# A change to a kernel

A Trainium2 kernel in raw Bass. Each change is traced through the code before it is run; then its result is given, and at the end why.

## The inputs

From the reference program:

~~~python
kernel_name = 'mk_early_fusion_d1_tok_img768_r4_7822e2'
~~~

The reference program's inputs, by name, type and shape:

~~~text
x: float32 [32, 3, 224, 224]
txt: float32 [32, 128, 192]
L0_tok_W_lin: float32 [192, 768]
L0_tok_b_lin: float32 [192]
L0_tok_cls_token: float32 [1, 192]
L0_attn_qkv_w: float32 [3, 192, 192]
L0_attn_c_proj_w: float32 [192, 192]
L0_ffn_shared_gate: float32 [192, 384]
L0_ffn_shared_up: float32 [192, 384]
L0_ffn_shared_down: float32 [384, 192]
L0_ffn_routed_gate: float32 [3, 192, 384]
L0_ffn_routed_up: float32 [3, 192, 384]
L0_ffn_routed_down: float32 [3, 384, 192]
L0_ffn_router_w: float32 [192, 3]
L0_ffn_routing_bias: float32 [3]
~~~

## The kernel

This version passes the check below. Parts that the changes do not touch are left out, as marked.

~~~python
from contextlib import ExitStack
import concourse.bass as bass
from concourse import mybir
F32 = mybir.dt.float32
F32R = mybir.dt.float32r
I32 = mybir.dt.int32
ALU = mybir.AluOpType
ACT = mybir.ActivationFunctionType
AX_X = mybir.AxisListType.X
BATCH, CHANNELS, IMAGE = 32, 3, 224
GRID = 14
PATCH = IMAGE // GRID
PATCH_DIM = CHANNELS * PATCH * PATCH
PATCHES = GRID * GRID
TXT, DIM = 128, 192
HEADS, HEAD_DIM = 12, 16
EXPERTS, INNER = 3, 384
FFNS = EXPERTS + 1
TOKENS = 1 + PATCHES + TXT
LN_EPS, RMS_EPS, ATTN_SCALE = 1e-5, 1.1920928955078125e-07, 0.12
RSQRT_MAGIC = 0x5F3759DF
RSQRT_STEPS = 11
P = 128
KT = PATCH_DIM // P
TILES = 3
# ... lines 26 to 28 left out
COLS = COLS0 + 2 * P
TILE_AT = [0, COLS0, COLS0 + P]
TILE_COLS = [COLS0, P, P]
QK = 2 * DIM
REST = DIM - P
WIDE = DIM + REST
PAIRS = HEADS // 2
GROUP = 4
GROUPS = HEADS // GROUP
SLOT = 32
P_COLS = COLS + 3 * P
W_QKV, W_PROJ, W_FFN = 0, 3 * DIM, 4 * DIM
W_ROUTER = W_FFN + FFNS * 2 * INNER
R_COLS = EXPERTS + EXPERTS % 2
W_ALL = W_ROUTER + R_COLS
CHUNKS = INNER // P
UNITS = FFNS * CHUNKS
PE_ORDER = """
# ... lines 47 to 49 left out
score_a5 value1 gate5 score_b5 norm1_turn0 up5 gate6 norm1_turn1 up6 down2 gate7 value2 up7
y_to_rows0 y_to_rows1 y_to_rows2 gate8 up8 project_qk0 y_to_cols0 y_to_cols1 down3 project_qk1
project_qk2 down4 project_y gate9 up9 gate10 down5 up10 project_v gate11 up11 norm2_turn0
norm2_turn1 down6 router down7
""".split()
ACT_ORDER = """
q_keep0 residual q_keep1 tanh0 q_keep2 tanh1 q_keep3 q_keep4 q_keep5 exp_a0 exp_b0 tanh2 exp_a1
exp_b1 tanh3 exp_b2 exp_a2 exp_b3 exp_a3 norm1_apply tanh4 exp_a4 y_keep0 exp_b4 exp_a5 tanh5
y_keep1 tanh6 exp_b5 tanh7 norm1_hi0 norm1_hi1 y_keep2 tanh8 y_hi0 y_hi1 square tanh9 tanh10
norm2_apply tanh11 v_keep0 v_keep1 norm2_hi0 norm2_hi1 qk_hi0 qk_hi1 lo_copy0 lo_copy1 router_exp
""".split()
DVE_ORDER = """
k_keep0 gate0 k_keep1 k_keep2 up0 k_keep3 k_keep4 gate1 up1 k_keep5 gate2 h0 norm1_stats0 up2
norm1_stats1 norm1_stats2 norm1_newton0 norm1_newton1 norm1_newton2 norm1_newton3 norm1_newton4
norm1_newton5 norm1_newton6 norm1_newton7 norm1_newton8 gate3 sum0 norm1_newton9 norm1_newton10
norm1_newton11 up3 gate4 sum1 up4 gate5 up5 gate6 up6 sum2 norm1_lo0 norm1_lo1 gate7 up7 y_rows
gate8 up8 y_lo0 y_lo1 sum3 rms_sum0 sum4 rms_sum1 h1 rms_newton0 norm2_stats0 rms_newton1
norm2_stats1 rms_newton2 norm2_stats2 gate9 norm2_newton0 norm2_newton1 norm2_newton2 rms_newton3
norm2_newton3 norm2_newton4 rms_newton4 norm2_newton5 norm2_newton6 norm2_newton7 rms_newton5
norm2_newton8 up9 norm2_newton9 rms_newton6 norm2_newton10 sum5 norm2_newton11 gate10 rms_newton7
rotate0 rms_newton8 up10 rotate1 rms_newton9 gate11 rms_newton10 up11 rotate2 norm2_lo0 norm2_lo1
sum6 lo_part0 lo_part1 router_bias_add sum7 router_pick0 router_pick1 router_pick2 router_pick3
router_pick4 router_pick5 router_pick6 router_pick7
""".split()
def named(step):
    name = step.rstrip("0123456789")
    return (name, int(step[len(name):] or 0)) if name != "h" else (step, 0)
class Signal:
    def __init__(self, sem, per_batch):
        self.sem, self.per_batch = sem, per_batch
    def at(self, batch, count):
        return self.per_batch * batch + count
def later(batch):
    return not (isinstance(batch, int) and batch == 0)
def build(nc, xp, txt, w_tok, bias, cls, w_a, w_b, w_down, b_router, rot_cos, rot_sin,
          mask0, mask1, identity, out):
    with ExitStack() as ctx:
        def sb(name, shape, dt=F32):
            return ctx.enter_context(nc.sbuf_tensor(name, shape, dt))
        def signal(name, per_batch):
            return Signal(ctx.enter_context(nc.semaphore(name)), per_batch)
        ident = sb("ident", [P, P])
        ident_r = sb("ident_r", [P, P], F32R)
        bias_rows = sb("bias_rows", [P, DIM])
        router_bias = sb("router_bias", [P, EXPERTS])
        cos_t = sb("cos_t", [P, TILES, HEAD_DIM])
        sin_t = sb("sin_t", [P, TILES, HEAD_DIM // 2])
        causal0 = sb("causal0", [REAL0, COLS0])
        causal1 = sb("causal1", [P, P])
# ... lines 99 to 104 left out
        h0 = sb("h0", [P, TILES, DIM])
# ... lines 106 to 117 left out
        residual = sb("residual", [P, TILES, DIM])
# ... lines 119 to 123 left out
        y_rows = sb("y_rows", [P, TILES, WIDE])
# ... lines 125 to 129 left out
        x_n2 = sb("x_n2", [P, TILES, WIDE])
        xt2 = sb("xt2", [P, 4, COLS], F32R)
        logit = sb("logit", [P, TILES, EXPERTS])
        route = sb("route", [P, 8, TILES, EXPERTS])
# ... lines 134 to 137 left out
        ps = ctx.enter_context(nc.psum_tensor("ps", [P, 8, 512], F32))
        GATE, UP, DOWN = 5, 6, 7
        s_const = ctx.enter_context(nc.semaphore("constants_loaded"))
        RAW = 4
        s_raw = [ctx.enter_context(nc.semaphore(f"raw_weights_{j}_loaded")) for j in range(RAW)]
        s_down = ctx.enter_context(nc.semaphore("raw_down_loaded"))
        s_split = ctx.enter_context(nc.semaphore("weights_split"))
        s_clear = ctx.enter_context(nc.semaphore("buffers_cleared"))
        s_halve = ctx.enter_context(nc.semaphore("down_halved"))
# ... lines 147 to 161 left out
        gate_done = signal("gate_done", UNITS)
        up_done = signal("up_done", UNITS)
        down_done = signal("down_done", 2 * FFNS)
        router_done = signal("router_done", 1)
        res_kept = signal("res_kept", 1)
        n1_applied = signal("n1_applied", 1)
        xt_hi = signal("xt_hi", 2)
# ... lines 169 to 177 left out
        n2_applied = signal("n2_applied", 1)
        xt2_hi = signal("xt2_hi", 2)
        tanh_done = signal("tanh_done", UNITS)
        exp_logit = signal("exp_logit", 1)
# ... lines 182 to 193 left out
        h1_ready = signal("h1_ready", 1)
        n2_ready = signal("n2_ready", 1)
        xt2_lo = signal("xt2_lo", 2)
        logit_ready = signal("logit_ready", 1)
        gate_used = signal("gate_used", UNITS)
        h_ready = signal("h_ready", UNITS)
        summed = signal("summed", 2 * FFNS)
        chain1 = signal("chain1", 3 + RSQRT_STEPS + 2 + RSQRT_STEPS)
        chain2 = signal("chain2", 1 + 3 + RSQRT_STEPS + 8)
        def shaped(view, dims, offset=0):
            return bass.AP(view.tensor, view.offset + offset, [list(view.ap[0]), *dims])
        def f32(view):
            return view.bitcast(F32)
        def hi_lo(a, part):
            first, step = ((0, 2), (0, 3))[a] if part == 0 else ((1, 2), (1, 1))[a]
            return shaped(qk_split[a][:], [[4 * HEAD_DIM, TILES * HEADS], [step * HEAD_DIM, 2], [1, HEAD_DIM]],
                          first * HEAD_DIM)
# ... lines 211 to 215 left out
        def turns(engine, turn):
            turn(-1, True, False, False)
            turn(0, True, True, False)
            turn(1, True, True, True)
            with engine.Fori(2, BATCH - 1) as i:
                turn(i, True, True, True)
            turn(BATCH - 1, False, True, True)
            turn(BATCH, False, False, True)
        @block.sync
        def _(sp):
            sp.dma_start(w_tok_s[:], w_tok).then_inc(s_const, 16)
            sp.dma_start(x_s[:], xp[0]).then_inc(x_loaded.sem, 16)
            sp.dma_start(bias_rows[:], bias.partition_broadcast(P)).then_inc(s_const, 16)
            sp.wait_ge(s_clear, 1)
            sp.dma_start(h0[REAL0 - 1:REAL0, 0, :], cls).then_inc(s_const, 16)
            sp.dma_start(h0[:, 2, :], txt[0]).then_inc(txt_loaded.sem, 16)
            sp.dma_start(ident[:], identity).then_inc(s_const, 16)
            sp.dma_start(cos_t[:], rot_cos).then_inc(s_const, 16)
            sp.dma_start(sin_t[:], rot_sin).then_inc(s_const, 16)
            sp.dma_start(causal0[:], mask0).then_inc(s_const, 16)
            sp.dma_start(causal1[:], mask1).then_inc(s_const, 16)
            sp.dma_start(router_bias[:], b_router.partition_broadcast(P)).then_inc(s_const, 16)
            for j in range(RAW):
                if j >= 2:
                    sp.wait_ge(s_split, 4 * (j - 1))
                sp.dma_start(raw_a[j], w_a[:, j * piece:(j + 1) * piece]).then_inc(s_raw[j], 16)
                sp.dma_start(raw_b[j], w_b[:, j * piece:(j + 1) * piece]).then_inc(s_raw[j], 16)
            sp.dma_start(w_down_s[:], w_down).then_inc(s_down, 16)
            def turn(i, s1, s2, s3):
                b1, b2, b3 = i + 1, i, i - 1
                if s1 and s2:
                    sp.wait_ge(res_kept.sem, res_kept.at(b2, 1))
                    sp.wait_ge(n1_applied.sem, n1_applied.at(b2, 1))
                    sp.dma_start(h0[:, 2, :], txt[b1]).then_inc(txt_loaded.sem, 16)
                if s1 and not (isinstance(i, int) and b1 + 1 >= BATCH):
                    sp.wait_ge(embedded.sem, embedded.at(b1, 2))
                    sp.dma_start(x_s[:], xp[b1 + 1]).then_inc(x_loaded.sem, 16)
                if s3:
                    sp.wait_ge(summed.sem, summed.at(b3, 2 * FFNS))
                    sp.dma_start(out[b3, 1:REAL0, :], o[0:PATCHES0, 0, :]).then_inc(stored.sem, 16)
                    sp.dma_start(out[b3, 0:1, :], o[PATCHES0:REAL0, 0, :]).then_inc(stored.sem, 16)
                    sp.dma_start(out[b3, REAL0:REAL0 + P, :], o[:, 1, :]).then_inc(stored.sem, 16)
                    sp.dma_start(out[b3, REAL0 + P:TOKENS, :], o[:, 2, :]).then_inc(stored.sem, 16)
            turn(-1, True, False, False)
            turn(0, True, True, False)
            turn(1, True, True, True)
            with sp.Fori(2, BATCH - 2) as i:
                turn(i, True, True, True)
            turn(BATCH - 2, True, True, True)
            turn(BATCH - 1, False, True, True)
            turn(BATCH, False, False, True)
            sp.wait_ge(stored.sem, stored.at(BATCH - 1, 64))
        @block.tensor
        def _(pe):
            def mm(dst, lhs, rhs, first, last):
                return nc.tensor.matmul(dst, lhs, rhs, start=first, stop=last)
            def turned(dst, src):
                return nc.tensor.transpose(dst, src, ident[0:src.shape[0], 0:src.shape[0]])
            def tile_cols(t):
                return slice(TILE_AT[t], TILE_AT[t] + TILE_COLS[t])
            def row_cols(t):
                return slice(TILE_AT[t], TILE_AT[t] + P)
            def split_by_rows(dst, act_t, cols, w0, w1):
                w = slice(w0, w1)
                mm(dst, act_t[:, 0, cols], wa_hi[:, w], True, False)
                mm(dst, act_t[:, 0, cols], wa_lo[:, w], False, False)
                mm(dst, act_t[:, 1, cols], wa_hi[:, w], False, False)
                mm(dst, act_t[:, 2, cols], wb[:, w], False, False)
                return mm(dst, act_t[:, 3, cols], wb[:, w], False, True)
            def split_by_cols(dst, act_t, w0):
                w = slice(w0, w0 + P)
                mm(dst, wa_hi[:, w], act_t[:, 0, :], True, False)
                mm(dst, wa_hi[:, w], act_t[:, 1, :], False, False)
                mm(dst, wa_lo[:, w], act_t[:, 0, :], False, False)
                mm(dst, wb[:, w], act_t[:, 2, :], False, False)
                return mm(dst, wb[:, w], act_t[:, 3, :], False, True)
            def turn_rows(half, rows, bank, done):
                for t in range(TILES):
                    last = turned(ps[:, bank + half, tile_cols(t)], rows[0:TILE_COLS[t], t, half * P:half * P + P])
                last.then_inc(done.sem, 1)
            def qk_turn(n, b):
                m, bank = n // 2, n % 4
                if n == 0:
                    pe.wait_ge(qk_hi.sem, qk_hi.at(b, 2))
                    pe.wait_ge(lo_copied.sem, lo_copied.at(b, 2))
                    if later(b):
                        pe.wait_ge(xt2_hi.sem, xt2_hi.at(b - 1, 2))
                        pe.wait_ge(xt2_lo.sem, xt2_lo.at(b - 1, 2))
                if n >= 4:
                    kept = kt_kept if n % 2 else qt_kept
# ... lines 306 to 312 left out
            def embed(t, b, s2):
                if t == 0:
                    pe.wait_ge(x_loaded.sem, x_loaded.at(b, 16))
                    if s2 and later(b - 1):
                        pe.wait_ge(logit_ready.sem, logit_ready.at(b - 2, 1))
                n = [PATCHES0, P][t]
                at = [0, PATCHES0][t]
                for j in range(KT):
                    last = mm(ps[0:n, 4, t * DIM:(t + 1) * DIM], x_s[:, j, at:at + n], w_tok_s[:, j, :], j == 0, j == KT - 1)
                last.then_inc(embedded.sem, 1)
# ... lines 323 to 343 left out
            def value(g, b, s1):
                if g == 0:
                    pe.wait_ge(v_kept.sem, v_kept.at(b, 2))
                    if s1:
                        pe.wait_ge(h0_ready.sem, h0_ready.at(b + 1, 2))
                    else:
                        pe.wait_ge(logit_ready.sem, logit_ready.at(b - 1, 1))
                else:
                    pe.wait_ge(y_kept.sem, y_kept.at(b, g))
                pe.wait_ge(masked_a.sem, masked_a.at(b, 2 * g + 2))
# ... lines 354 to 373 left out
            def project_qk(t, b, s2):
                if t == 0:
                    pe.wait_ge(xt_hi.sem, xt_hi.at(b, 2))
                    pe.wait_ge(xt_lo.sem, xt_lo.at(b, 2))
                    if s2:
                        pe.wait_ge(y_ready.sem, y_ready.at(b - 1, 1))
                split_by_rows(ps[:, t, 0:QK], xt, row_cols(t), W_QKV, W_QKV + QK).then_inc(qk_done.sem, 1)
            def project_v(b, s2):
                if s2:
                    if later(b):
                        pe.wait_ge(h1_ready.sem, h1_ready.at(b - 1, 1))
                for t in range(TILES):
                    last = split_by_rows(ps[:, 3 + t // 2, (t % 2) * DIM:(t % 2 + 1) * DIM], xt, row_cols(t),
                                         W_QKV + QK, W_QKV + 3 * DIM)
                    if t:
                        last.then_inc(v_done.sem, 1)
            def project_y(b):
                pe.wait_ge(yt_hi.sem, yt_hi.at(b, 2))
                pe.wait_ge(yt_lo.sem, yt_lo.at(b, 2))
                for t in range(TILES):
                    last = split_by_rows(ps[:, 3 + t // 2, (t % 2) * DIM:(t % 2 + 1) * DIM], yt, row_cols(t),
                                         W_PROJ, W_PROJ + DIM)
                    if t:
                        last.then_inc(proj_done.sem, 1)
            def router(b):
                pe.wait_ge(xt2_hi.sem, xt2_hi.at(b, 2))
                pe.wait_ge(xt2_lo.sem, xt2_lo.at(b, 2))
                for t in range(TILES):
                    last = split_by_rows(ps[:, 4, t * R_COLS:(t + 1) * R_COLS], xt2, row_cols(t), W_ROUTER, W_ALL)
                last.then_inc(router_done.sem, 1)
            def gate(k, b):
                if k == 0:
                    pe.wait_ge(xt2_hi.sem, xt2_hi.at(b, 2))
                    pe.wait_ge(xt2_lo.sem, xt2_lo.at(b, 2))
                if k or later(b):
                    pe.wait_ge(gate_used.sem, gate_used.at(b, k))
                w = W_FFN + (k // CHUNKS) * 2 * INNER + (k % CHUNKS) * P
                split_by_cols(ps[:, GATE, 0:COLS], xt2, w).then_inc(gate_done.sem, 1)
            def up(k, b):
                if k == 0:
                    pe.wait_ge(xt2_hi.sem, xt2_hi.at(b, 2))
                    pe.wait_ge(xt2_lo.sem, xt2_lo.at(b, 2))
                if k or later(b):
                    pe.wait_ge(h_ready.sem, h_ready.at(b, k))
                w = W_FFN + (k // CHUNKS) * 2 * INNER + (k % CHUNKS) * P + INNER
                split_by_cols(ps[:, UP, 0:COLS], xt2, w).then_inc(up_done.sem, 1)
            def down(n, b):
                e = n // 2
                if n % 2 == 0:
                    pe.wait_ge(h_ready.sem, h_ready.at(b, CHUNKS * (e + 1)))
                if n or later(b):
                    pe.wait_ge(summed.sem, summed.at(b, n))
                for t in ([0, 1] if n % 2 == 0 else [2]):
                    for c in range(CHUNKS):
                        last = mm(ps[:, DOWN, (t % 2) * DIM:(t % 2 + 1) * DIM], ht[:, e % 2, c, row_cols(t)],
                                  w_down_s[:, CHUNKS * e + c, :], c == 0, c == CHUNKS - 1)
                last.then_inc(down_done.sem, 1)
            def turn(i, s1, s2, s3):
                b1, b2, b3 = i + 1, i, i - 1
                for name in PE_ORDER:
                    step, k = named(name)
                    if step == "qk_turn" and s2:
                        qk_turn(k, b2)
                    if step == "embed" and s1:
                        embed(k, b1, s2)
                    if step == "score_a" and s2:
                        score_a(k, b2)
                    if step == "score_b" and s2:
                        score_b(k, b2)
                    if step == "value" and s2:
                        value(k, b2, s1)
                    if step == "norm1_turn" and s1:
                        pe.wait_ge(n1_applied.sem, n1_applied.at(b1, 1))
                        if s2:
                            pe.wait_ge(exp0_done.sem, exp0_done.at(b2, PAIRS))
                        turn_rows(k, x_n, 0, n1_turned)
                    if step == "y_to_rows" and s2:
                        y_to_rows(k, b2, s1)
                    if step == "y_to_cols" and s2:
                        pe.wait_ge(y_ready.sem, y_ready.at(b2, 1))
                        turn_rows(k, y_rows, 3, yt_turned)
                    if step == "project_y" and s2:
                        project_y(b2)
                    if step == "project_qk" and s1:
                        project_qk(k, b1, s2)
                    if step == "project_v" and s1:
                        project_v(b1, s2)
                    if step == "router" and s2:
                        router(b2)
                    if step == "norm2_turn" and s2:
                        pe.wait_ge(n2_applied.sem, n2_applied.at(b2, 1))
                        if s1:
                            pe.wait_ge(v_kept.sem, v_kept.at(b1, 2))
                        turn_rows(k, x_n2, 3, n2_turned)
                    if step == "gate" and s3:
                        gate(k, b3)
                    if step == "up" and s3:
                        up(k, b3)
                    if step == "down" and s3:
                        down(k, b3)
            pe.wait_ge(s_const, 16 * 9)
            pe.wait_ge(s_split, 4 * RAW)
            pe.wait_ge(s_halve, 2)
            turns(pe, turn)
        @block.scalar
        def _(act):
            def copy(dst, src):
                return nc.scalar.activation(dst, src, ACT.Copy)
            def apply_norm(dst, src, coef):
                for t in range(TILES):
                    for a, z in ((0, 0), (P, REST)):
                        last = nc.scalar.activation(dst[:, t, a + z:DIM + z], src[:, t, a:DIM], ACT.Identity,
                                                    bias=coef[:, 3, t:t + 1], scale=coef[:, 0, t:t + 1])
                return last
            def turn(i, s1, s2, s3):
                b1, b2, b3 = i + 1, i, i - 1
                for name in ACT_ORDER:
                    step, k = named(name)
                    if step == "residual" and s2:
                        act.wait_ge(h0_ready.sem, h0_ready.at(b2, 2))
                        act.wait_ge(txt_loaded.sem, txt_loaded.at(b2, 16))
                        if later(b2):
                            act.wait_ge(h1_ready.sem, h1_ready.at(b2 - 1, 1))
                        copy(residual[:], h0[:]).then_inc(res_kept.sem, 1)
                    if step == "norm1_apply" and s1:
                        act.wait_ge(n1_ready.sem, n1_ready.at(b1, 1))
                        if later(b1):
                            act.wait_ge(n1_turned.sem, n1_turned.at(b1 - 1, 2))
                        apply_norm(x_n, h0, rstd).then_inc(n1_applied.sem, 1)
                    if step == "norm1_hi" and s1:
                        if later(b1):
# ... lines 505 to 560 left out
                    if step == "norm2_apply" and s2:
                        act.wait_ge(n2_ready.sem, n2_ready.at(b2, 1))
                        if later(b2):
                            act.wait_ge(n2_turned.sem, n2_turned.at(b2 - 1, 2))
                        apply_norm(x_n2, h1, rstd2).then_inc(n2_applied.sem, 1)
                    if step == "norm2_hi" and s2:
                        if s3:
                            act.wait_ge(up_done.sem, up_done.at(b3, UNITS))
                        act.wait_ge(n2_turned.sem, n2_turned.at(b2, k + 1))
                        copy(xt2[:, 2 * k, :], ps[:, 3 + k, 0:COLS]).then_inc(xt2_hi.sem, 1)
                    if step == "router_exp" and s2:
                        act.wait_ge(logit_ready.sem, logit_ready.at(b2, 1))
                        nc.scalar.activation(route[:, 0], logit[:], ACT.Exp, scale=-1.0).then_inc(exp_logit.sem, 1)
                    if step == "tanh" and s3:
                        act.wait_ge(gate_done.sem, gate_done.at(b3, k + 1))
                        if k or later(b3):
                            act.wait_ge(gate_used.sem, gate_used.at(b3, k))
                        nc.scalar.activation(tanh_g[:], ps[:, GATE, 0:COLS], ACT.Tanh, scale=0.5).then_inc(tanh_done.sem, 1)
            turns(act, turn)
        @block.gpsimd
        def _(pool):
            def mask_a(p, b):
                slot = (2 * p) % (2 * GROUP)
                pool.wait_ge(exp0_done.sem, exp0_done.at(b, p + 1))
                d0 = probs[0:REAL0, slot:slot + 2, 0:COLS0]
                nc.gpsimd.tensor_tensor(d0, d0, shaped(causal0[:], [[0, 2], [1, COLS0]]), ALU.mult).then_inc(masked_a.sem, 1)
            def mask_b(p, b):
                slot = (2 * p) % (2 * GROUP)
                pool.wait_ge(exp1_done.sem, exp1_done.at(b, p + 1))
                d1 = probs[:, slot:slot + 2, COLS:P_COLS]
                d1 = shaped(d1, [[P_COLS, 2], [2 * P, 2], [1, P]])
                nc.gpsimd.tensor_tensor(d1, d1, shaped(causal1[:], [[0, 2], [0, 2], [1, P]]), ALU.mult).then_inc(masked_b.sem, 1)
            def turn(i, s1, s2, s3):
                if s2:
                    for p in range(PAIRS):
                        mask_a(p, i)
                        mask_b(p, i)
            turns(pool, turn)
        @block.vector
        def _(dve):
            v = nc.vector
            steps = {chain1: 0, chain2: 0}
            def link(chain, instruction):
                steps[chain] += 1
                instruction.then_inc(chain.sem, 1)
            def chained(chain, b):
                if steps[chain] or later(b):
                    dve.wait_ge(chain.sem, chain.at(b, steps[chain]))
            def rsqrt_step(n, chain, b, x, y, tmp):
                chained(chain, b)
# ... lines 611 to 629 left out
            def norm_newton(n, chain, b, mv, coef, ready):
                if n < RSQRT_STEPS:
                    rsqrt_step(n, chain, b, coef[:, 1, :], coef[:, 0, :], coef[:, 2, :])
                else:
                    chained(chain, b)
                    v.scalar_tensor_tensor(out=coef[:, 3, :], in0=mv[:, :, 0], scalar=-1.0, in1=coef[:, 0, :],
                                           op0=ALU.mult, op1=ALU.mult).then_inc(ready.sem, 1)
            def keep_low(h, dst, src_bank, hi_signal, b, lo_signal):
                dve.wait_ge(hi_signal.sem, hi_signal.at(b, h + 1))
                v.tensor_tensor(dst[:, 2 * h + 1, :], ps[:, src_bank + h, 0:COLS], f32(dst[:, 2 * h, :]),
                                ALU.subtract).then_inc(lo_signal.sem, 1)
# ... lines 641 to 649 left out
            def rotate(part, b):
# ... lines 651 to 663 left out
                if part == 1:
                    r = shaped(rotated[:], [[HEAD_DIM, TILES * 2 * HEADS], [half, 2], [1, quarter]])
                    cr = crossed[:].rearrange("p t h (a d) -> p (t h) a d", a=2)
                    dve.wait_ge(banks_read.sem, banks_read.at(b, 1))
                    v.tensor_tensor(r, r, cr, ALU.add).then_inc(rot_added.sem, 1)
                if part == 2:
                    dve.wait_ge(rot_added.sem, rot_added.at(b, 1))
# ... lines 671 to 679 left out
            def lo_part(a, b):
                dve.wait_ge(qk_hi.sem, qk_hi.at(b, a + 1))
                hi, lo = f32(hi_lo(a, 0)), hi_lo(a, 1)
                v.tensor_tensor(lo[:, :, 0], normed[a][:], hi[:, :, 0], ALU.subtract).then_inc(qk_lo.sem, 1)
            def router_bias_add(b):
                bias3 = shaped(router_bias[:], [[0, TILES], [1, EXPERTS]])
                raw_logits = shaped(ps[:, 4, 0:1], [[R_COLS, TILES], [1, EXPERTS]])
                dve.wait_ge(router_done.sem, router_done.at(b, 1))
                v.tensor_tensor(logit[:], raw_logits, bias3, ALU.add).then_inc(logit_ready.sem, 1)
            def router_pick(n, b):
                s = [route[:, 2, :, e] for e in range(EXPERTS)]
                keep = [route[:, 3, :, e] for e in range(EXPERTS)]
                m = [route[:, 4, :, e] for e in range(EXPERTS)]
                if n == 0:
                    dve.wait_ge(exp_logit.sem, exp_logit.at(b, 1))
                    link(chain2, v.tensor_scalar(route[:, 1], route[:, 0], 1.0, None, ALU.add))
                    return
                chained(chain2, b)
                if n == 1:
                    link(chain2, v.reciprocal(route[:, 2], route[:, 1]))
                elif n == 2:
                    v.tensor_tensor(m[0], s[1], s[2], ALU.min)
                    v.tensor_tensor(m[1], s[1], s[0], ALU.is_gt)
                    v.tensor_tensor(m[2], s[0], s[1], ALU.min)
                    link(chain2, v.tensor_tensor(keep[1], s[1], s[2], ALU.is_ge))
                elif n == 3:
                    v.tensor_tensor(keep[0], s[0], m[0], ALU.is_ge)
                    v.tensor_tensor(keep[1], keep[1], m[1], ALU.max)
                    link(chain2, v.tensor_tensor(keep[2], s[2], m[2], ALU.is_gt))
                elif n == 4:
                    link(chain2, v.tensor_tensor(route[:, 5], route[:, 2], route[:, 3], ALU.mult))
                elif n == 5:
                    link(chain2, v.tensor_reduce(route[:, 4, :, 0], route[:, 5], AX_X, ALU.add))
                elif n == 6:
                    link(chain2, v.reciprocal(route[:, 4, :, 1], route[:, 4, :, 0]))
                else:
                    total = shaped(route[:, 4, :, 1:2], [[EXPERTS, TILES], [0, EXPERTS]])
                    link(chain2, v.tensor_tensor(route[:, 6], route[:, 5], total, ALU.mult))
            def gate(k, b):
                if k or later(b):
                    dve.wait_ge(h_ready.sem, h_ready.at(b, k))
                dve.wait_ge(tanh_done.sem, tanh_done.at(b, k + 1))
                v.scalar_tensor_tensor(out=gated[:], in0=tanh_g[:], scalar=1.0, in1=ps[:, GATE, 0:COLS],
                                       op0=ALU.add, op1=ALU.mult).then_inc(gate_used.sem, 1)
            def up(k, b):
                dve.wait_ge(up_done.sem, up_done.at(b, k + 1))
                dve.wait_ge(gate_used.sem, gate_used.at(b, k + 1))
                v.tensor_tensor(ht[:, (k // CHUNKS) % 2, k % CHUNKS, :], gated[:], ps[:, UP, 0:COLS],
                                ALU.mult).then_inc(h_ready.sem, 1)
            def sum_up(n, b):
                e = n // 2
                dve.wait_ge(down_done.sem, down_done.at(b, n + 1))
                if n == 0:
                    if later(b):
                        dve.wait_ge(stored.sem, stored.at(b - 1, 64))
                tiles = [0, 1] if n % 2 == 0 else [2]
                if e:
                    dve.wait_ge(summed.sem, summed.at(b, n - 1))
                for t in tiles:
                    d = ps[:, DOWN, (t % 2) * DIM:(t % 2 + 1) * DIM]
                    if e == 0:
                        last = v.tensor_tensor(o[:, t, :], d, h1[:, t, :], ALU.add)
                    else:
                        last = v.scalar_tensor_tensor(out=o[:, t, :], in0=d, scalar=route[:, 6, t, e - 1:e],
                                                      in1=o[:, t, :], op0=ALU.mult, op1=ALU.add)
                last.then_inc(summed.sem, 1)
            def turn(i, s1, s2, s3):
                b1, b2, b3 = i + 1, i, i - 1
                steps[chain1] = steps[chain2] = 0
                for name in DVE_ORDER:
                    step, k = named(name)
                    if step == "k_keep" and s2:
# ... lines 752 to 756 left out
                    if step == "h0" and s1:
# ... lines 758 to 760 left out
                        for t, n in enumerate((PATCHES0, P)):
                            v.tensor_tensor(h0[0:n, t, :], ps[0:n, 4, t * DIM:(t + 1) * DIM], bias_rows[0:n, :],
                                            ALU.add).then_inc(h0_ready.sem, 1)
                    if step == "norm1_stats" and s1 and k:
                        norm_stats(k, chain1, b1, stats, mean_var, rstd)
# ... lines 766 to 811 left out
                    elif step == "norm2_stats" and s2:
                        dve.wait_ge(h1_ready.sem, h1_ready.at(b2, 1))
                        if later(b2):
                            dve.wait_ge(n2_applied.sem, n2_applied.at(b2 - 1, 1))
                        for t in range(TILES):
                            last = v.bn_stats(stats2[:, t, :], h1[:, t, :])
                        link(chain2, last)
                    if step == "norm2_newton" and s2:
                        norm_newton(k, chain2, b2, mean_var2, rstd2, n2_ready)
                    if step == "norm2_lo" and s2:
                        keep_low(k, xt2, 3, xt2_hi, b2, xt2_lo)
                    if step == "router_bias_add" and s2:
                        router_bias_add(b2)
                    if step == "router_pick" and s2:
                        router_pick(k, b2)
                    if step == "gate" and s3:
                        gate(k, b3)
                    if step == "up" and s3:
                        up(k, b3)
                    if step == "sum" and s3:
                        sum_up(k, b3)
                assert not s1 or steps[chain1] == chain1.per_batch, steps[chain1]
                assert not s2 or steps[chain2] == chain2.per_batch, steps[chain2]
            v.memset(h0[:], 0.0).then_inc(s_clear, 1)
            v.memset(v_ones[:], 1.0)
            for j in range(RAW):
                w = slice(j * piece, (j + 1) * piece)
# ... lines 839 to 842 left out
                v.tensor_tensor(wa_lo[:, w], raw_a[j], f32(wa_hi[:, w]), ALU.subtract).then_inc(s_split, 1)
                v.tensor_tensor(wb[REST:P, w], raw_b[j][REST:P], f32(wb[REST:P, w]), ALU.subtract).then_inc(s_split, 1)
            dve.wait_ge(s_down, 16)
            v.tensor_scalar(w_down_s[:], w_down_s[:], 0.5, None, ALU.mult).then_inc(s_halve, 1)
            dve.wait_ge(s_const, 16 * 9)
            v.tensor_copy(ident_r[:], ident[:]).then_inc(s_halve, 1)
            dve.wait_ge(s_split, 4 * RAW)
            turns(dve, turn)
def kernel(x, txt, L0_tok_W_lin, L0_tok_b_lin, L0_tok_cls_token, L0_attn_qkv_w, L0_attn_c_proj_w,
# ... lines 852 to 856 left out
    x, txt = np.asarray(x), np.asarray(txt)
    xp = x.reshape(BATCH, CHANNELS, GRID, PATCH, GRID, PATCH).transpose(0, 1, 3, 5, 2, 4)
    xp = xp.reshape(BATCH, KT, P, PATCHES).transpose(0, 2, 1, 3)
    w_tok = np.asarray(L0_tok_W_lin).T.reshape(KT, P, DIM).transpose(1, 0, 2)
    qkv = np.asarray(L0_attn_qkv_w).transpose(2, 0, 1).reshape(DIM, 3 * DIM)
    proj = np.asarray(L0_attn_c_proj_w).T
    gates = [np.asarray(L0_ffn_shared_gate), *np.asarray(L0_ffn_routed_gate)]
    ups = [np.asarray(L0_ffn_shared_up), *np.asarray(L0_ffn_routed_up)]
    w = np.concatenate([qkv, proj, *[a for pair in zip(gates, ups) for a in pair],
                        np.asarray(L0_ffn_router_w), np.zeros((DIM, R_COLS - EXPERTS), np.float32)], axis=1)
    w_a, w_b = w[:P], np.concatenate([w[P:], w[P:]], axis=0)
    downs = np.concatenate([np.asarray(L0_ffn_shared_down)[None], np.asarray(L0_ffn_routed_down)], axis=0)
    w_down = downs.reshape(UNITS, P, DIM).transpose(1, 0, 2)
    row = np.arange(P)
# ... lines 871 to 875 left out
    rot_cos = np.concatenate([half_cos, half_cos], axis=2)
    rot_sin = np.concatenate([sin, -sin], axis=2)
# ... lines 878 to 880 left out
    sent = {
        "xp": xp, "txt": txt, "w_tok": w_tok, "bias": np.asarray(L0_tok_b_lin).reshape(1, DIM),
        "cls": np.asarray(L0_tok_cls_token), "w_a": w_a, "w_b": w_b, "w_down": w_down,
        "b_router": np.asarray(L0_ffn_routing_bias).reshape(1, EXPERTS),
        "rot_cos": rot_cos, "rot_sin": rot_sin, "mask0": mask0, "mask1": mask1,
        "identity": np.eye(P, dtype=np.float32),
    }
    nc = bacc.Bacc("TRN2", target_bir_lowering=False, num_devices=1)
    arrays, args = {}, {}
    for name, a in sent.items():
        a = np.ascontiguousarray(a)
        arrays[f"in_{name}"] = a
        args[name] = nc.dram_tensor(f"in_{name}", a.shape, mybir.dt.from_np(a.dtype), kind="ExternalInput").ap()
    for name in ("bias", "b_router"):
        args[name] = args[name][0]
    out = nc.dram_tensor("out_0", (BATCH, TOKENS, DIM), F32, kind="ExternalOutput").ap()
    build(nc, out=out, **args)
# ... lines 898 to 900 left out
~~~

## The check

Each version is built for the chip and then run in the instruction-level simulator with its race detector on. The run must end, and the outputs must be finite and agree with the reference within bounds. A version can fail by a data race, a semaphore race, a deadlock, NaN or inf, wrong values, a read of memory that it has not written, or a refusal by the build. The simulator fills memory that was never written with NaN and refuses most reads of bytes that still belong to an earlier tile.

## Change 1, to the kernel above

~~~diff
--- before.py
+++ after.py
@@ -38,9 +38,7 @@
 SLOT = 32
 P_COLS = COLS + 3 * P
 W_QKV, W_PROJ, W_FFN = 0, 3 * DIM, 4 * DIM
-W_ROUTER = W_FFN + FFNS * 2 * INNER
-R_COLS = EXPERTS + EXPERTS % 2
-W_ALL = W_ROUTER + R_COLS
+W_ALL = W_FFN + FFNS * 2 * INNER
 CHUNKS = INNER // P
 UNITS = FFNS * CHUNKS
 PE_ORDER = """
@@ -50,26 +48,26 @@
 score_a5 value1 gate5 score_b5 norm1_turn0 up5 gate6 norm1_turn1 up6 down2 gate7 value2 up7
 y_to_rows0 y_to_rows1 y_to_rows2 gate8 up8 project_qk0 y_to_cols0 y_to_cols1 down3 project_qk1
 project_qk2 down4 project_y gate9 up9 gate10 down5 up10 project_v gate11 up11 norm2_turn0
-norm2_turn1 down6 router down7
+norm2_turn1 down6 down7
 """.split()
 ACT_ORDER = """
-q_keep0 residual q_keep1 tanh0 q_keep2 tanh1 q_keep3 q_keep4 q_keep5 exp_a0 exp_b0 tanh2 exp_a1
+q_keep0 residual q_keep1 tanh0 q_keep2 tanh1 q_keep3 q_keep4 q_keep5 exp_a0 exp_b0 tanh2 router_exp exp_a1
 exp_b1 tanh3 exp_b2 exp_a2 exp_b3 exp_a3 norm1_apply tanh4 exp_a4 y_keep0 exp_b4 exp_a5 tanh5
 y_keep1 tanh6 exp_b5 tanh7 norm1_hi0 norm1_hi1 y_keep2 tanh8 y_hi0 y_hi1 square tanh9 tanh10
-norm2_apply tanh11 v_keep0 v_keep1 norm2_hi0 norm2_hi1 qk_hi0 qk_hi1 lo_copy0 lo_copy1 router_exp
+norm2_apply tanh11 v_keep0 v_keep1 norm2_hi0 norm2_hi1 qk_hi0 qk_hi1 lo_copy0 lo_copy1
 """.split()
 DVE_ORDER = """
-k_keep0 gate0 k_keep1 k_keep2 up0 k_keep3 k_keep4 gate1 up1 k_keep5 gate2 h0 norm1_stats0 up2
+k_keep0 gate0 k_keep1 k_keep2 up0 k_keep3 k_keep4 gate1 up1 k_keep5 router_sum gate2 h0 norm1_stats0 up2
 norm1_stats1 norm1_stats2 norm1_newton0 norm1_newton1 norm1_newton2 norm1_newton3 norm1_newton4
 norm1_newton5 norm1_newton6 norm1_newton7 norm1_newton8 gate3 sum0 norm1_newton9 norm1_newton10
-norm1_newton11 up3 gate4 sum1 up4 gate5 up5 gate6 up6 sum2 norm1_lo0 norm1_lo1 gate7 up7 y_rows
+norm1_newton11 up3 router_pick0 gate4 router_pick1 sum1 router_pick2 up4 router_pick3
+gate5 router_pick4 up5 router_pick5 gate6 router_pick6 up6 router_pick7 sum2 norm1_lo0 norm1_lo1 gate7 up7 y_rows
 gate8 up8 y_lo0 y_lo1 sum3 rms_sum0 sum4 rms_sum1 h1 rms_newton0 norm2_stats0 rms_newton1
 norm2_stats1 rms_newton2 norm2_stats2 gate9 norm2_newton0 norm2_newton1 norm2_newton2 rms_newton3
 norm2_newton3 norm2_newton4 rms_newton4 norm2_newton5 norm2_newton6 norm2_newton7 rms_newton5
 norm2_newton8 up9 norm2_newton9 rms_newton6 norm2_newton10 sum5 norm2_newton11 gate10 rms_newton7
 rotate0 rms_newton8 up10 rotate1 rms_newton9 gate11 rms_newton10 up11 rotate2 norm2_lo0 norm2_lo1
-sum6 lo_part0 lo_part1 router_bias_add sum7 router_pick0 router_pick1 router_pick2 router_pick3
-router_pick4 router_pick5 router_pick6 router_pick7
+sum6 lo_part0 lo_part1 sum7
 """.split()
 def named(step):
     name = step.rstrip("0123456789")
@@ -81,7 +79,7 @@
         return self.per_batch * batch + count
 def later(batch):
     return not (isinstance(batch, int) and batch == 0)
-def build(nc, xp, txt, w_tok, bias, cls, w_a, w_b, w_down, b_router, rot_cos, rot_sin,
+def build(nc, xp, txt, w_tok, bias, cls, w_a, w_b, w_down, w_router, b_router, rot_cos, rot_sin,
           mask0, mask1, identity, out):
     with ExitStack() as ctx:
         def sb(name, shape, dt=F32):
@@ -92,6 +90,10 @@
         ident_r = sb("ident_r", [P, P], F32R)
         bias_rows = sb("bias_rows", [P, DIM])
         router_bias = sb("router_bias", [P, EXPERTS])
+        router_w = sb("router_w", [P, EXPERTS, DIM])
+        routed = sb("routed", [P, TILES, EXPERTS, DIM])
+        folded = sb("folded", [P, TILES, EXPERTS, DIM // 2])
+        folded2 = sb("folded2", [P, TILES, EXPERTS, DIM // 4])
         cos_t = sb("cos_t", [P, TILES, HEAD_DIM])
         sin_t = sb("sin_t", [P, TILES, HEAD_DIM // 2])
         causal0 = sb("causal0", [REAL0, COLS0])
@@ -162,7 +164,6 @@
         gate_done = signal("gate_done", UNITS)
         up_done = signal("up_done", UNITS)
         down_done = signal("down_done", 2 * FFNS)
-        router_done = signal("router_done", 1)
         res_kept = signal("res_kept", 1)
         n1_applied = signal("n1_applied", 1)
         xt_hi = signal("xt_hi", 2)
@@ -194,12 +195,15 @@
         h1_ready = signal("h1_ready", 1)
         n2_ready = signal("n2_ready", 1)
         xt2_lo = signal("xt2_lo", 2)
+        routed_by = signal("routed_by", 3)
+        logit_summed = signal("logit_summed", 1)
         logit_ready = signal("logit_ready", 1)
         gate_used = signal("gate_used", UNITS)
         h_ready = signal("h_ready", UNITS)
         summed = signal("summed", 2 * FFNS)
         chain1 = signal("chain1", 3 + RSQRT_STEPS + 2 + RSQRT_STEPS)
-        chain2 = signal("chain2", 1 + 3 + RSQRT_STEPS + 8)
+        chain2 = signal("chain2", 1 + 3 + RSQRT_STEPS)
+        chain3 = signal("chain3", 8)
         def shaped(view, dims, offset=0):
             return bass.AP(view.tensor, view.offset + offset, [list(view.ap[0]), *dims])
         def f32(view):
@@ -235,6 +239,7 @@
             sp.dma_start(causal0[:], mask0).then_inc(s_const, 16)
             sp.dma_start(causal1[:], mask1).then_inc(s_const, 16)
             sp.dma_start(router_bias[:], b_router.partition_broadcast(P)).then_inc(s_const, 16)
+            sp.dma_start(router_w[:], w_router.partition_broadcast(P)).then_inc(s_const, 16)
             for j in range(RAW):
                 if j >= 2:
                     sp.wait_ge(s_split, 4 * (j - 1))
@@ -313,8 +318,6 @@
             def embed(t, b, s2):
                 if t == 0:
                     pe.wait_ge(x_loaded.sem, x_loaded.at(b, 16))
-                    if s2 and later(b - 1):
-                        pe.wait_ge(logit_ready.sem, logit_ready.at(b - 2, 1))
                 n = [PATCHES0, P][t]
                 at = [0, PATCHES0][t]
                 for j in range(KT):
@@ -346,8 +349,6 @@
                     pe.wait_ge(v_kept.sem, v_kept.at(b, 2))
                     if s1:
                         pe.wait_ge(h0_ready.sem, h0_ready.at(b + 1, 2))
-                    else:
-                        pe.wait_ge(logit_ready.sem, logit_ready.at(b - 1, 1))
                 else:
                     pe.wait_ge(y_kept.sem, y_kept.at(b, g))
                 pe.wait_ge(masked_a.sem, masked_a.at(b, 2 * g + 2))
@@ -395,12 +396,6 @@
                                          W_PROJ, W_PROJ + DIM)
                     if t:
                         last.then_inc(proj_done.sem, 1)
-            def router(b):
-                pe.wait_ge(xt2_hi.sem, xt2_hi.at(b, 2))
-                pe.wait_ge(xt2_lo.sem, xt2_lo.at(b, 2))
-                for t in range(TILES):
-                    last = split_by_rows(ps[:, 4, t * R_COLS:(t + 1) * R_COLS], xt2, row_cols(t), W_ROUTER, W_ALL)
-                last.then_inc(router_done.sem, 1)
             def gate(k, b):
                 if k == 0:
                     pe.wait_ge(xt2_hi.sem, xt2_hi.at(b, 2))
@@ -458,8 +453,6 @@
                         project_qk(k, b1, s2)
                     if step == "project_v" and s1:
                         project_v(b1, s2)
-                    if step == "router" and s2:
-                        router(b2)
                     if step == "norm2_turn" and s2:
                         pe.wait_ge(n2_applied.sem, n2_applied.at(b2, 1))
                         if s1:
@@ -471,7 +464,7 @@
                         up(k, b3)
                     if step == "down" and s3:
                         down(k, b3)
-            pe.wait_ge(s_const, 16 * 9)
+            pe.wait_ge(s_const, 16 * 10)
             pe.wait_ge(s_split, 4 * RAW)
             pe.wait_ge(s_halve, 2)
             turns(pe, turn)
@@ -562,14 +555,17 @@
                         act.wait_ge(n2_ready.sem, n2_ready.at(b2, 1))
                         if later(b2):
                             act.wait_ge(n2_turned.sem, n2_turned.at(b2 - 1, 2))
+                            act.wait_ge(routed_by.sem, routed_by.at(b2 - 1, 1))
                         apply_norm(x_n2, h1, rstd2).then_inc(n2_applied.sem, 1)
                     if step == "norm2_hi" and s2:
                         if s3:
                             act.wait_ge(up_done.sem, up_done.at(b3, UNITS))
                         act.wait_ge(n2_turned.sem, n2_turned.at(b2, k + 1))
                         copy(xt2[:, 2 * k, :], ps[:, 3 + k, 0:COLS]).then_inc(xt2_hi.sem, 1)
-                    if step == "router_exp" and s2:
-                        act.wait_ge(logit_ready.sem, logit_ready.at(b2, 1))
+                    if step == "router_exp" and s3:
+                        act.wait_ge(logit_ready.sem, logit_ready.at(b3, 1))
+                        if later(b3):
+                            act.wait_ge(chain3.sem, chain3.at(b3 - 1, 8))
                         nc.scalar.activation(route[:, 0], logit[:], ACT.Exp, scale=-1.0).then_inc(exp_logit.sem, 1)
                     if step == "tanh" and s3:
                         act.wait_ge(gate_done.sem, gate_done.at(b3, k + 1))
@@ -590,16 +586,33 @@
                 d1 = probs[:, slot:slot + 2, COLS:P_COLS]
                 d1 = shaped(d1, [[P_COLS, 2], [2 * P, 2], [1, P]])
                 nc.gpsimd.tensor_tensor(d1, d1, shaped(causal1[:], [[0, 2], [0, 2], [1, P]]), ALU.mult).then_inc(masked_b.sem, 1)
+            def router(b):
+                pool.wait_ge(n2_applied.sem, n2_applied.at(b, 1))
+                x = shaped(x_n2[:], [[WIDE, TILES], [0, EXPERTS], [1, P]])
+                w = shaped(router_w[:], [[0, TILES], [DIM, EXPERTS], [1, P]])
+                nc.gpsimd.tensor_tensor(routed[:, :, :, 0:P], x, w, ALU.mult)
+                x = shaped(x_n2[:], [[WIDE, TILES], [0, EXPERTS], [1, REST]], P)
+                w = shaped(router_w[:], [[0, TILES], [DIM, EXPERTS], [1, REST]], P)
+                nc.gpsimd.tensor_tensor(routed[:, :, :, P:DIM], x, w, ALU.mult).then_inc(routed_by.sem, 1)
+                pool.wait_ge(routed_by.sem, routed_by.at(b, 1))
+                nc.gpsimd.tensor_tensor(folded[:], routed[:, :, :, 0:DIM // 2], routed[:, :, :, DIM // 2:DIM],
+                                        ALU.add).then_inc(routed_by.sem, 1)
+                if later(b):
+                    pool.wait_ge(logit_ready.sem, logit_ready.at(b - 1, 1))
+                pool.wait_ge(routed_by.sem, routed_by.at(b, 2))
+                nc.gpsimd.tensor_tensor(folded2[:], folded[:, :, :, 0:DIM // 4], folded[:, :, :, DIM // 4:DIM // 2],
+                                        ALU.add).then_inc(routed_by.sem, 1)
             def turn(i, s1, s2, s3):
                 if s2:
                     for p in range(PAIRS):
                         mask_a(p, i)
                         mask_b(p, i)
+                    router(i)
             turns(pool, turn)
         @block.vector
         def _(dve):
             v = nc.vector
-            steps = {chain1: 0, chain2: 0}
+            steps = {chain1: 0, chain2: 0, chain3: 0}
             def link(chain, instruction):
                 steps[chain] += 1
                 instruction.then_inc(chain.sem, 1)
@@ -681,40 +694,43 @@
                 dve.wait_ge(qk_hi.sem, qk_hi.at(b, a + 1))
                 hi, lo = f32(hi_lo(a, 0)), hi_lo(a, 1)
                 v.tensor_tensor(lo[:, :, 0], normed[a][:], hi[:, :, 0], ALU.subtract).then_inc(qk_lo.sem, 1)
-            def router_bias_add(b):
+            def router_sum(b):
                 bias3 = shaped(router_bias[:], [[0, TILES], [1, EXPERTS]])
-                raw_logits = shaped(ps[:, 4, 0:1], [[R_COLS, TILES], [1, EXPERTS]])
-                dve.wait_ge(router_done.sem, router_done.at(b, 1))
-                v.tensor_tensor(logit[:], raw_logits, bias3, ALU.add).then_inc(logit_ready.sem, 1)
+                dve.wait_ge(routed_by.sem, routed_by.at(b, 3))
+                if later(b):
+                    dve.wait_ge(exp_logit.sem, exp_logit.at(b - 1, 1))
+                v.tensor_reduce(logit[:], folded2[:], AX_X, ALU.add).then_inc(logit_summed.sem, 1)
+                dve.wait_ge(logit_summed.sem, logit_summed.at(b, 1))
+                v.tensor_tensor(logit[:], logit[:], bias3, ALU.add).then_inc(logit_ready.sem, 1)
             def router_pick(n, b):
                 s = [route[:, 2, :, e] for e in range(EXPERTS)]
                 keep = [route[:, 3, :, e] for e in range(EXPERTS)]
                 m = [route[:, 4, :, e] for e in range(EXPERTS)]
                 if n == 0:
                     dve.wait_ge(exp_logit.sem, exp_logit.at(b, 1))
-                    link(chain2, v.tensor_scalar(route[:, 1], route[:, 0], 1.0, None, ALU.add))
+                    link(chain3, v.tensor_scalar(route[:, 1], route[:, 0], 1.0, None, ALU.add))
                     return
-                chained(chain2, b)
+                chained(chain3, b)
                 if n == 1:
-                    link(chain2, v.reciprocal(route[:, 2], route[:, 1]))
+                    link(chain3, v.reciprocal(route[:, 2], route[:, 1]))
                 elif n == 2:
                     v.tensor_tensor(m[0], s[1], s[2], ALU.min)
                     v.tensor_tensor(m[1], s[1], s[0], ALU.is_gt)
                     v.tensor_tensor(m[2], s[0], s[1], ALU.min)
-                    link(chain2, v.tensor_tensor(keep[1], s[1], s[2], ALU.is_ge))
+                    link(chain3, v.tensor_tensor(keep[1], s[1], s[2], ALU.is_ge))
                 elif n == 3:
                     v.tensor_tensor(keep[0], s[0], m[0], ALU.is_ge)
                     v.tensor_tensor(keep[1], keep[1], m[1], ALU.max)
-                    link(chain2, v.tensor_tensor(keep[2], s[2], m[2], ALU.is_gt))
+                    link(chain3, v.tensor_tensor(keep[2], s[2], m[2], ALU.is_gt))
                 elif n == 4:
-                    link(chain2, v.tensor_tensor(route[:, 5], route[:, 2], route[:, 3], ALU.mult))
+                    link(chain3, v.tensor_tensor(route[:, 5], route[:, 2], route[:, 3], ALU.mult))
                 elif n == 5:
-                    link(chain2, v.tensor_reduce(route[:, 4, :, 0], route[:, 5], AX_X, ALU.add))
+                    link(chain3, v.tensor_reduce(route[:, 4, :, 0], route[:, 5], AX_X, ALU.add))
                 elif n == 6:
-                    link(chain2, v.reciprocal(route[:, 4, :, 1], route[:, 4, :, 0]))
+                    link(chain3, v.reciprocal(route[:, 4, :, 1], route[:, 4, :, 0]))
                 else:
                     total = shaped(route[:, 4, :, 1:2], [[EXPERTS, TILES], [0, EXPERTS]])
-                    link(chain2, v.tensor_tensor(route[:, 6], route[:, 5], total, ALU.mult))
+                    link(chain3, v.tensor_tensor(route[:, 6], route[:, 5], total, ALU.mult))
             def gate(k, b):
                 if k or later(b):
                     dve.wait_ge(h_ready.sem, h_ready.at(b, k))
@@ -745,7 +761,7 @@
                 last.then_inc(summed.sem, 1)
             def turn(i, s1, s2, s3):
                 b1, b2, b3 = i + 1, i, i - 1
-                steps[chain1] = steps[chain2] = 0
+                steps[chain1] = steps[chain2] = steps[chain3] = 0
                 for name in DVE_ORDER:
                     step, k = named(name)
                     if step == "k_keep" and s2:
@@ -820,10 +836,10 @@
                         norm_newton(k, chain2, b2, mean_var2, rstd2, n2_ready)
                     if step == "norm2_lo" and s2:
                         keep_low(k, xt2, 3, xt2_hi, b2, xt2_lo)
-                    if step == "router_bias_add" and s2:
-                        router_bias_add(b2)
-                    if step == "router_pick" and s2:
-                        router_pick(k, b2)
+                    if step == "router_sum" and s3:
+                        router_sum(b3)
+                    if step == "router_pick" and s3:
+                        router_pick(k, b3)
                     if step == "gate" and s3:
                         gate(k, b3)
                     if step == "up" and s3:
@@ -832,6 +848,7 @@
                         sum_up(k, b3)
                 assert not s1 or steps[chain1] == chain1.per_batch, steps[chain1]
                 assert not s2 or steps[chain2] == chain2.per_batch, steps[chain2]
+                assert not s3 or steps[chain3] == chain3.per_batch, steps[chain3]
             v.memset(h0[:], 0.0).then_inc(s_clear, 1)
             v.memset(v_ones[:], 1.0)
             for j in range(RAW):
@@ -844,7 +861,7 @@
                 v.tensor_tensor(wb[REST:P, w], raw_b[j][REST:P], f32(wb[REST:P, w]), ALU.subtract).then_inc(s_split, 1)
             dve.wait_ge(s_down, 16)
             v.tensor_scalar(w_down_s[:], w_down_s[:], 0.5, None, ALU.mult).then_inc(s_halve, 1)
-            dve.wait_ge(s_const, 16 * 9)
+            dve.wait_ge(s_const, 16 * 10)
             v.tensor_copy(ident_r[:], ident[:]).then_inc(s_halve, 1)
             dve.wait_ge(s_split, 4 * RAW)
             turns(dve, turn)
@@ -862,8 +879,7 @@
     proj = np.asarray(L0_attn_c_proj_w).T
     gates = [np.asarray(L0_ffn_shared_gate), *np.asarray(L0_ffn_routed_gate)]
     ups = [np.asarray(L0_ffn_shared_up), *np.asarray(L0_ffn_routed_up)]
-    w = np.concatenate([qkv, proj, *[a for pair in zip(gates, ups) for a in pair],
-                        np.asarray(L0_ffn_router_w), np.zeros((DIM, R_COLS - EXPERTS), np.float32)], axis=1)
+    w = np.concatenate([qkv, proj, *[a for pair in zip(gates, ups) for a in pair]], axis=1)
     w_a, w_b = w[:P], np.concatenate([w[P:], w[P:]], axis=0)
     downs = np.concatenate([np.asarray(L0_ffn_shared_down)[None], np.asarray(L0_ffn_routed_down)], axis=0)
     w_down = downs.reshape(UNITS, P, DIM).transpose(1, 0, 2)
@@ -881,6 +897,7 @@
     sent = {
         "xp": xp, "txt": txt, "w_tok": w_tok, "bias": np.asarray(L0_tok_b_lin).reshape(1, DIM),
         "cls": np.asarray(L0_tok_cls_token), "w_a": w_a, "w_b": w_b, "w_down": w_down,
+        "w_router": np.asarray(L0_ffn_router_w).T.reshape(1, EXPERTS * DIM),
         "b_router": np.asarray(L0_ffn_routing_bias).reshape(1, EXPERTS),
         "rot_cos": rot_cos, "rot_sin": rot_sin, "mask0": mask0, "mask1": mask1,
         "identity": np.eye(P, dtype=np.float32),
@@ -891,7 +908,7 @@
         a = np.ascontiguousarray(a)
         arrays[f"in_{name}"] = a
         args[name] = nc.dram_tensor(f"in_{name}", a.shape, mybir.dt.from_np(a.dtype), kind="ExternalInput").ap()
-    for name in ("bias", "b_router"):
+    for name in ("bias", "b_router", "w_router"):
         args[name] = args[name][0]
     out = nc.dram_tensor("out_0", (BATCH, TOKENS, DIM), F32, kind="ExternalOutput").ap()
     build(nc, out=out, **args)
~~~

### Trace

1. The diff, in order.
- Constants: `W_ROUTER`, `R_COLS` go; `W_ALL` = 768 + 4·768 = 3840 (was 3844).
- Orders: PE drops `router`; ACT moves `router_exp` behind `tanh2`; DVE adds `router_sum` behind `k_keep5`, puts `router_pick0..7` between `up3` and `sum2`.
- `build` takes `w_router`; new SBUF `router_w`, `routed`, `folded`, `folded2`.
- Signals: `router_done` goes; `routed_by` (3), `logit_summed` (1), `chain3` (8) come; `chain2` falls to 15.
- SP: a tenth DMA on `s_const`, into `router_w`.
- PE: the `logit_ready` waits in `embed` and `value` go; `router` (bank 4) goes; `s_const` wait becomes 160.
- ACT: `norm2_apply` waits on `routed_by`; `router_exp` moves to s3/b3 with a `chain3` wait.
- Pool: new `router(b)`, four `tensor_tensor` over `x_n2`, `router_w`, `routed`, `folded`, `folded2`.
- DVE: `router_sum` replaces `router_bias_add`; picks use `chain3`, b3; `s_const` wait 160.
- Host: `w` loses router columns; `w_router` sent as [1, 576].

2. Counts. `s_const` increments: w_tok, bias, cls, ident, cos, sin, causal0, causal1, router_bias, router_w: ten, 160, matching both waits. `chain3` gets one link per pick, 8. `chain2` loses those 8 and stands at 15. The line defining `piece` is left out.

3. Space and operands. Per partition, the four new buffers take 2304 + 6912 + 3456 + 1728 = 14400 bytes. Many allocations are left out, so no total can be formed. All Pool operands are SBUF fp32 starting at partition 0, with three free dims. `x` reaches column 2·256 + 191 of 768; `w` reaches 2·192 + 191 = 575 of 576. Columns 0:192 of `x_n2` hold the normed row: `apply_norm` with (a, z) = (0, 0) writes `dst[:, t, 0:DIM]` on all partitions. The two folds give 192 → 96 → 48, and the reduce over X leaves [P, 3, 3], the shape of `logit`. `.T.reshape(1, 576)` puts expert e at offset 192·e, as `[DIM, EXPERTS]` reads it.

4. Is `router_w` loaded before Pool reads it? Pool has no `s_const` wait, but `n2_applied.at(0, 1)` follows `n2_ready`, raised by DVE after `dve.wait_ge(s_const, 16 * 10)`. The load is ordered through that chain.

5. `x_n2`. Pool waits on `n2_applied.at(b, 1)` before reading. ACT overwrites for b only after `routed_by.at(b - 1, 1)`, raised by the second product. The first product carries no increment; the Trainium skill, GPSIMD Engine Reference, gives each core its own 16 partitions in turn, and both products are elementwise on the core's own partitions. The same ACT wait keeps Pool from reaching 3b+1 before ACT needed 3(b−1)+1.

6. Pool's own buffers. `routed_by` values: b=0 gives 1, 2, 3; b=31 gives 94, 95, 96. The fold waits on 3b+1, the second fold on 3b+2. `routed` of b+1 is written after Pool waited on 3b+2, so the fold of b has finished. `folded` of b+1 overwrites what the second fold of b read: before it Pool waits on 3(b+1)+1, which lies above that fold's increment, 3b+3. `folded2` of b waits on `logit_ready.at(b - 1, 1)`, which follows the reduce of b−1 through `logit_summed`.

7. `logit` and `route`. `router_sum(b)` waits on 3b+3 and on `exp_logit.at(b - 1, 1)`, so ACT has read the old `logit`. `router_exp(b)` waits on `logit_ready.at(b, 1)` and `chain3.at(b - 1, 8)` = 8b, after the picks that read `route[:, 0]`. `router_pick7(b)` writes `route[:, 6]`; the last reader of b−1 is `sum7`, and `sum0(b)` earlier waited on `stored.at(b - 1, 64)`, which follows `summed` 8b.

8. Does the first reader of `route[:, 6]` wait for its writer? The order now reads `up6 router_pick7 sum2`. `sum_up(2, b)` has e = 1 and reads `scalar=route[:, 6, t, e - 1:e]`. Its waits are `down_done.at(b, 3)` and `summed.at(b, 1)`. `summed` 1 comes from `sum0`, issued long before `router_pick7`. `down2` waits on `h_ready.at(b, 6)`, raised by `up5`, and on `summed.at(b, 2)`, raised by `sum1`; both stand before `router_pick7`. No line waits on `chain3.at(b, 8)` before `sum2`: the only such wait is ACT's, one turn later.

9. Previously the pick ran a turn earlier, and the next batch's `chained(chain2, b)` or many cross-engine waits lay between; that distance is gone. The Trainium skill, VectorE: DVE Perf Modes, warns that the drain does not make a same-engine read-after-write safe: a small result used as the next op's per-partition scalar was read stale in every trial without a semaphore. Here the writer is the instruction directly ahead, and the read is exactly a pointer scalar. The unordered pair first occurs at turn 1 (b3 = 0) and returns for every batch.

10. Removed PE waits. They guarded bank 4 against the router's logits, and no router matmul writes bank 4 now. The last other user of banks 3 and 4 in the turn before is `norm2_turn(b−2)`, read by `norm2_hi` and `norm2_lo`; `qk_turn` at n = 0 waits on `xt2_hi` and `xt2_lo` of that batch, and `gate0` does too. Where `embed` stands in `PE_ORDER` is left out, as is the rest of `value`, so this place is not decided by printed lines; a miss would also be a race.

11. Can the new waits form a cycle? Turn 1: `router_sum(0)` needs `routed_by` 3; Pool's `router(0)` needs only `n2_applied(0)` from turn 0. Pool's `router(1)` needs `logit_ready(0)`, raised early in DVE's turn 1. `router_exp(0)` follows `tanh2`; `router_sum` precedes DVE `gate2` and, beside `routed_by`, depends on `k_keep5`, `up1` and earlier steps, which need only ACT steps ahead of `tanh2`. `router_pick0` follows `up3` and needs `router_exp`, which ACT issues before `tanh3`. At turn 32, `router_sum(31)` needs 96, reached in Pool's turn 31. No cycle shows.

12. Weighing. The SBUF total and the omitted PE order stay open, and a refusal for space would come first, though 14 KiB of growth gives no printed evidence for it. The unguarded read of `route[:, 6]` by `sum2` straight after `router_pick7` lacks an ordering on every schedule and is met at turn 1. The forecast is a data race on `route` in SBUF.

Verdict before the run: it fails with a data race (chance of passing: 14 in 100).

### Result

The version failed with a data race.

~~~text
RaceCondition: Single-core race (core 0)
READ(route) without proper synchronization with prior op WRITE(route) which is DVE instruction #205, but this READ is only synchronized with DVE instructions through #203.
Prior Instruction I-3263 : DVE TensorTensor wait:S[chain3]>=7 out=[dt.float32@route_set+54:[[72, 128], [1, 9]]] in=[dt.float32@route_set+45:[[72, 128], [1, 9]], dt.float32@route_set+37:[[72, 128], [3, 3], [0, 3]]] op=AluOpType.mult  update:S[chain3]++1
Current Instruction I-3266 : DVE TensorScalarPtr wait:S[summed]>=1 out=[dt.float32@o_set:[[576, 128], [1, 192]]] in=[dt.float32@ps_set+3584:[[4096, 128], [1, 192]], dt.float32@route_set+54:[[72, 128], [1, 1]], dt.float32@o_set:[[576, 128], [1, 192]]] op0=AluOpType.mult reverse0=False op1=AluOpType.add reverse1=False apply_transpose=False is_tensor_scalar_addr=False is_scalar_tensor_tensor=True is_tensor_tensor_scan=False negate_second_output=False 
~~~

## Trying a fix

Step 8 found it. The write, DVE #205 with `wait:S[chain3]>=7`, is `router_pick7`, storing `route[:, 6]` at `route_set+54`; the read with `wait:S[summed]>=1` is `sum_up(2, 0)`. DVE is synchronized only through #203, so the sum must wait for `chain3` at 8.

~~~diff
--- before.py
+++ after.py
@@ -752,4 +752,5 @@
                 if e:
                     dve.wait_ge(summed.sem, summed.at(b, n - 1))
+                    dve.wait_ge(chain3.sem, chain3.at(b, 8))
                 for t in tiles:
                     d = ps[:, DOWN, (t % 2) * DIM:(t % 2 + 1) * DIM]
~~~

`router_pick7` brings `chain3` to 8(b + 1) before `sum2` is issued, so the new wait covers the write and cannot block itself. The next `chain3` increment follows all these waits in DVE order, so no count is confused. The remaining risk is a second fault later in turn 1 or in the last turns, where bank 4 lost its `logit_ready` waits; `qk_turn0` still waits for its readers. Chance of passing: 85 in 100.

The patched version passed the check.

The pass confirms, for the simulator, that this order was missing and that bank 4 does not need the removed `logit_ready` waits; a chip did not run it. The patch cures the fault; `sum3` to `sum7` repeat a wait that `sum2` has met. It gives up only the unsafe overlap. "before `sum2` is issued" is false: the increment comes at completion. "in the last turns" is too narrow: `embed` lost its wait in turns 1 to 30, and its place after `qk_turn0` was guessed.

## Why change 1 failed

The rule that decides it comes from the message and the Trainium skill, VectorE: DVE Perf Modes: a read after a write on VectorE needs a wait or an explicit drain between them. In the passing kernel the pick ran a turn earlier, and `summed`, raised by the later `sum0`, ordered it before the read. A chip would likely be harmed too (not run): that page measured a stale pointer scalar when a `tensor_reduce` directly ahead had written it.

The trace in hindsight. Step 8 decided it, by finding that no wait of `sum2` covers `router_pick7`; step 9 supplied the rule. Step 9 is wrong in one part: it offers the next batch's `chained(chain2, b)` as the old protection, but in the old `DVE_ORDER` every printed step that uses `chain2` in that turn stands after `sum2`, except where the left-out lines hide one. Step 2 left `piece` unseen. The first run built and reached turn 1, which settles the SBUF doubt of step 3. The patched version differs from it only by the added wait, so the bank 4 doubt of step 10 and the cycle question of step 11 are settled for the simulator. The trace named no second fault, and the pass shows none.

To carry over. When a reordering changes what stands between a DVE instruction that writes a tile and a DVE instruction that reads it, as a tensor or as a pointer scalar, check that the reader, or an instruction between the two on that engine, waits on a semaphore count that cannot be reached before the writer has completed, or that an explicit drain stands between them. Program order on the engine does not supply this.
